# A change to a kernel

A Trainium2 kernel in Tile. Each change is traced through the code before it is run; then its result is given, and at the end why.

## The inputs

From the reference program:

~~~python
kernel_name = 'mk_cond_resid_d4_seqx_r2_8e0f27'
~~~

The reference program's inputs, by name, type and shape:

~~~text
x: float32 [4, 1024, 512]
cond_1024: float32 [4, 512]
L0_cond_Wx: float32 [512, 512]
L0_cond_Wh: float32 [512, 512]
L0_cond_b: float32 [512]
L1_cond_conv_b: float32 [512]
L1_cond_Wp: float32 [512, 128]
L1_cond_bp: float32 [128]
L1_cond_Ws: float32 [512, 64]
L1_cond_bs: float32 [64]
L1_cond_A_log: float32 [64]
L1_cond_dt_log: float32 [64]
L1_cond_Wo: float32 [64, 512]
L1_cond_bo: float32 [512]
L2_cond_Wx: float32 [512, 2048]
L2_cond_Wh: float32 [512, 2048]
L2_cond_b: float32 [2048]
L3_cond_base_layer: float32 [512, 512]
L3_cond_w1: float32 [512, 512]
L3_cond_b1: float32 [512]
L3_cond_w2: float32 [512, 8192]
L3_cond_b2: float32 [8192]
L3_cond_ln_g: float32 [512]
L3_cond_ln_b: float32 [512]
~~~

## The kernel

This version passes the check below.

~~~python
from contextlib import ExitStack
import concourse.bass as bass
import concourse.tile as tile
from concourse import mybir
from concourse._compat import with_exitstack
from concourse.masks import make_identity
F32 = mybir.dt.float32
BF16 = mybir.dt.bfloat16
AF = mybir.ActivationFunctionType
ALU = mybir.AluOpType
PSUM = bass.MemoryType.PSUM
P = 128
B, T, D = 4, 1024, 512
KC = D // P
TC = 32
NCHUNK = T // TC
TOK = TC * B
CT = 32
TAPS = B
NG = 4 * KC
NS = 64
RANK = 8
WR = 2
W2_BUFS = 4
NP = 3
EPS = 1e-5
XBUFS = 3
UNROLL = 12
LOOPED = 25
SERIES = [1.0 / (2 * n + 1) for n in range(1, 8)]
@with_exitstack
def cond_resid_kernel(ctx: ExitStack, tc: tile.TileContext, a: dict, out: bass.AP):
    nc = tc.nc
    ctx.enter_context(tc.manual_schedule())
    const = ctx.enter_context(tc.tile_pool(name="const", bufs=1))
    state = ctx.enter_context(tc.tile_pool(name="state", bufs=1))
    work = ctx.enter_context(tc.tile_pool(name="work", bufs=1))
    small = ctx.enter_context(tc.tile_pool(name="small", bufs=2))
    psum = ctx.enter_context(tc.tile_pool(name="psum", bufs=1, space=PSUM))
    def load(pool, name, shape, src, eng):
        t = pool.tile(shape, F32, name=name, tag=name)
        eng.dma_start(out=t, in_=src)
        return t
    def quads(eng, dst, src):
        for j in range(4):
            eng.dma_start(out=dst[CT * j : CT * (j + 1)], in_=src[j])
    def load_rows(pool, name, src, n, eng):
        t = pool.tile([P, KC, n], F32, name=name, tag=name)
        quads(eng, t, src.rearrange("(j c q) n -> j q c n", j=4, c=KC))
        return t
    def load_vec(pool, name, src, m, eng):
        t = pool.tile([P, m, KC], F32, name=name, tag=name)
        quads(eng, t, src)
        return t
    xin = [state.tile([P, KC, TC, B], F32, name=f"xin{i}", tag=f"xin{i}") for i in range(XBUFS)]
    xw0 = [state.tile([P, KC, TC, B], F32, name=f"xw0{i}", tag=f"xw0{i}") for i in range(2)]
    h0 = [state.tile([P, KC, TC, B], F32, name=f"h0{i}", tag=f"h0{i}") for i in range(2)]
    x2 = [state.tile([P, KC, TC, B], F32, name=f"x2{i}", tag=f"x2{i}") for i in range(2)]
    xw2 = [state.tile([P, 4, KC, TC, B], F32, name=f"xw2{i}", tag=f"xw2{i}") for i in range(2)]
    h2 = [state.tile([P, KC, TC, NP, B], F32, name=f"h2{i}", tag=f"h2{i}") for i in range(2)]
    def turns(n, name, shape):
        return [state.tile(shape, F32, name=f"{name}{i}", tag=f"{name}{i}") for i in range(n)]
    tt2 = [turns(2, f"tt2{m}", [P, 4, 2, B + CT]) for m in range(2)]
    gc = [turns(4, f"gc{m}", [P, 5, 2, B]) for m in range(2)]
    prod = [turns(2, f"prod{m}", [P, 2, 2, B]) for m in range(2)]
    th2 = [turns(4, f"th2{m}", [P, 2, B]) for m in range(2)]
    tt0 = turns(1, "tt0", [P, KC, CT])
    pre0 = turns(2, "pre0", [P, KC, B])
    x1 = state.tile([P, KC, 3 + TC, B], F32, name="x1", tag="x1")
    s1 = state.tile([NS, B], F32, name="s1", tag="s1")
    def load_x(c, src):
        quads(nc.sync, xin[c % XBUFS].rearrange("p c t b -> p c (t b)"),
              src.rearrange("(c q) (j n) -> j q c n", c=KC, j=4))
    columns = lambda name: a[name].rearrange("(c q) j -> j q c", c=KC).unsqueeze(2)
    b0 = load_vec(const, "b0", a["b0"].rearrange("j (c q) -> j q c", q=CT).unsqueeze(2), 1, nc.scalar)
    condT = const.tile([P, KC, B], F32, name="condT", tag="condT")
    quads(nc.scalar, condT, a["condT"].rearrange("(c q) j b -> j q c b", c=KC))
    load_x(0, a["xT"][0])
    wx0 = load_rows(const, "wx0", a["Wx0"], D, nc.sync)
    wh0 = load_rows(const, "wh0", a["Wh0"], D, nc.scalar)
    prep_ctx = ExitStack()
    prep = prep_ctx.enter_context(tc.tile_pool(name="prep", bufs=1))
    vec = load(const, "vec", [P, 4], a["vec"], nc.gpsimd)
    ln_g = load_vec(prep, "ln_g", columns("ln_gT"), 1, nc.gpsimd)
    ln_b = load_vec(prep, "ln_b", columns("ln_bT"), 1, nc.gpsimd)
    bm1 = load(prep, "bm1", [P, KC], a["bm1T"], nc.gpsimd)
    bm2 = load(prep, "bm2", [P, 2, KC, RANK], a["bm2T"], nc.gpsimd)
    conv_b = load_vec(const, "conv_b", columns("conv_bT"), 1, nc.gpsimd)
    bo = load_vec(const, "bo", a["bo"].rearrange("j (c q) -> j q c", q=CT).unsqueeze(2), 1, nc.gpsimd)
    b2 = const.tile([P, 4, KC], F32, name="b2", tag="b2")
    for g in range(4):
        quads(nc.gpsimd, b2[:, g], a["b2"].rearrange("(g j) (c q) -> g j q c", g=4, q=CT)[g])
    load_x(1, a["xT"][1])
    load_x(2, a["xT"][2])
    layer = const.tile([P, B, KC, D], F32, name="layer", tag="layer")
    for c in (1, 0, 2, 3):
        quads(nc.sync, layer[:, c], a["Wh2"].rearrange("(j c q) (g n) -> j c q g n", j=4, c=KC, g=4)[:, c])
    wh2 = [const.tile([P, KC, 4 * D], BF16, name=f"wh2{i}", tag=f"wh2{i}") for i in range(NP)]
    wp = const.tile([P, TAPS, KC, 2 * NS], F32, name="wp", tag="wp")
    quads(nc.sync, wp[:, TAPS - 1], a["Wp"].rearrange("(j c q) n -> j q c n", j=4, c=KC))
    ws = load_rows(const, "ws", a["Ws"], NS, nc.sync)
    wo = load(const, "wo", [NS, D], a["Wo"], nc.sync)
    wx2 = load_rows(const, "wx2", a["Wx2"], 4 * D, nc.sync)
    w1 = layer[:, 1]
    base = layer[:, B - 1]
    w2 = {}
    def load_w2(j):
        n = j % W2_BUFS
        w = layer[:, 2 * (n // 2), 2 * (n % 2) : 2 * (n % 2) + 2].rearrange("p a n -> p (a n)")
        w2[j] = w.rearrange("p (r k n) -> p r k n", r=WR, k=KC)
        nc.sync.dma_start(out=w, in_=a["w2T"][j])
    NW2 = 2 * KC * RANK // WR
    def load_late():
        quads(nc.sync, w1, a["w1"].rearrange("(j c q) n -> j q c n", j=4, c=KC))
        for j in range(W2_BUFS):
            load_w2(j)
        quads(nc.sync, base, a["base"].rearrange("(j c q) n -> j q c n", j=4, c=KC))
    def upper(x):
        return x.bitcast(BF16)[..., 1::2]
    def split(h, n):
        nc.vector.tensor_tensor(h[:, :, n], h[:, :, n - 1], upper(h[:, :, n - 1]), ALU.subtract)
    ident = const.tile([P, P], F32, name="ident", tag="ident")
    make_identity(nc, ident)
    for h in h0:
        nc.vector.memset(h[:, :, TC - 1, :], 0.0)
    nc.vector.tensor_copy(h0[1][:, :, TC - 1, :], condT)
    nc.vector.tensor_scalar(h2[1][:, :, TC - 1, 0, :], condT, 2.0, None, ALU.mult)
    for n in range(1, NP):
        split(h2[1][:, :, TC - 1], n)
    for m in range(2):
        nc.vector.memset(gc[m][0][:, 4], 0.0)
    nc.vector.memset(x1[:, :, 0:3, :], 0.0)
    nc.vector.memset(s1, 0.0)
    acc0 = psum.tile([P, P], F32, name="acc0", tag="acc0")
    acc2 = [psum.tile([P, 2 * P], F32, name=f"acc2{i}", tag=f"acc2{i}") for i in range(2)]
    for t in (acc0, *acc2):
        nc.vector.memset(t, 0.0)
    def softplus_parts(dst, z, n, tag, cut=1):
        def tmp(what):
            return small.tile([NS, n], F32, name=f"{tag}{what}", tag=f"{tag}{what}", bufs=1)
        e, u, w, p = (tmp(x) for x in "euwp")
        v = nc.vector
        jobs = [
            lambda: v.scalar_tensor_tensor(e, z, -1.0, z, ALU.mult, ALU.min),
            lambda: nc.scalar.activation(e, e, AF.Exp),
            lambda: v.tensor_scalar(u, e, 2.0, None, ALU.add),
        ]
        for q in range(cut):
            cols = slice(q * n // cut, (q + 1) * n // cut)
            jobs.append(lambda cols=cols: v.reciprocal(u[:, cols], u[:, cols]))
        jobs += [
            lambda: v.tensor_mul(u, u, e),
            lambda: v.tensor_mul(w, u, u),
            lambda: v.tensor_scalar(p, w, 2.0 * SERIES[-1], None, ALU.mult),
        ]
        for s in SERIES[-2::-1]:
            jobs.append(lambda s=s: v.scalar_tensor_tensor(p, p, 2.0 * s, w, ALU.add, ALU.mult))
        jobs += [
            lambda: v.scalar_tensor_tensor(p, p, 2.0, u, ALU.add, ALU.mult),
            lambda: v.scalar_tensor_tensor(dst, z, 0.0, p, ALU.max, ALU.add),
        ]
        return jobs
    sp = const.tile([NS, 2], F32, name="sp", tag="sp")
    dt = sp[:, 1:2]
    dec1 = const.tile([NS, 1], F32, name="dec1", tag="dec1")
    decay = const.tile([NS, TC], F32, name="decay", tag="decay")
    def prepare_decay():
        for f in softplus_parts(sp, vec[:NS, 2:4], 2, "p"):
            f()
        nc.vector.tensor_mul(dec1, sp[:, 0:1], dt)
        nc.vector.tensor_scalar(dec1, dec1, -1.0, 1.0, ALU.mult, ALU.add)
        nc.vector.tensor_copy(decay, dec1.to_broadcast([NS, TC]))
    def fold_conv():
        whole = wp[:, TAPS - 1]
        ps = bank("pp", [P, 1])
        for k in range(KC):
            nc.tensor.matmul(ps, whole[:, k], conv_b[:, 0, k : k + 1], start=(k == 0), stop=(k == KC - 1))
        nc.vector.tensor_add(vec[:, 0:1], vec[:, 0:1], ps)
        for tap in range(TAPS):
            for k in range(KC):
                nc.gpsimd.tensor_scalar(wp[:, tap, k], whole[:, k], condT[:, k, tap : tap + 1], None, ALU.mult)
    b2s = const.tile([P, 4, KC], F32, name="b2s", tag="b2s")
    def scale_b2():
        nc.vector.tensor_scalar(b2s[:, 0:3], b2[:, 0:3], 0.5, None, ALU.mult)
        nc.vector.tensor_copy(b2s[:, 3], b2[:, 3])
    def split_wh2(k, g):
        w, scale, cols = layer[:, k, g], 0.5 if g == 3 else 0.25, slice(g * D, (g + 1) * D)
        part = [x[:, k, cols] for x in wh2]
        left = xw2[1][:, 2 + g % 2].rearrange("p c t b -> p (c t b)")
        def first():
            nc.scalar.activation(part[0], upper(w), AF.Copy, scale=scale)
            nc.vector.scalar_tensor_tensor(left, w, scale, part[0], ALU.mult, ALU.subtract)
        def second():
            nc.scalar.copy(part[1], upper(left))
            nc.vector.tensor_tensor(part[2], left, part[1], ALU.subtract)
        return first, second
    def bank(name, shape, tag="fill", bufs=2):
        return psum.tile(shape, F32, name=name, tag=tag, bufs=bufs)
    def project(dst, w, x, c0, bias, scale):
        ps = bank("proj", [P, TOK])
        def mm():
            for k in range(KC):
                nc.tensor.matmul(ps, w[:, k, c0 : c0 + P], x[:, k], start=(k == 0), stop=(k == KC - 1))
        def end():
            nc.scalar.activation(dst, ps, AF.Identity, bias=bias, scale=scale)
        return mm, end
    def project0(c, m):
        return project(
            xw0[c % 2][:, m].rearrange("p t b -> p (t b)"), wx0, xin[c % XBUFS], P * m, b0[:, 0, m : m + 1], 1.0
        )
    def project2(c, g, m):
        return project(
            xw2[c % 2][:, g, m].rearrange("p t b -> p (t b)"), wx2, x2[c % 2], g * D + P * m,
            b2s[:, g, m : m + 1], 1.0 if g == 3 else 0.5,
        )
    def rnn_mm(c, t):
        h = h0[c % 2] if t else h0[(c - 1) % 2]
        for k in range(KC):
            for j in range(4):
                nc.tensor.matmul(
                    acc0[CT * j : CT * j + B, :],
                    h[:, k, (t - 1) % TC, :], wh0[:, k, j * P : (j + 1) * P],
                    start=(k == 0), stop=(k == KC - 1),
                )
    def rnn_pre(c, t):
        tt, pre = tt0[0], pre0[t % 2]
        nc.vector.transpose(tt.rearrange("p c b -> p (c b)"), acc0)
        nc.vector.tensor_add(pre, xw0[c % 2][:, :, t, :], tt[:, :, :B])
    def rnn_h(c, t):
        nc.scalar.activation(h0[c % 2][:, :, t, :], pre0[t % 2], AF.Tanh)
    def lstm_mm(c, t, kh, mh, ks=(0, 1)):
        h = h2[c % 2] if t else h2[(c - 1) % 2]
        for k in (2 * kh + x for x in ks):
            parts = upper(h[:, k, (t - 1) % TC].rearrange("p s b -> p (s b)"))
            for n in range(NP):
                w = wh2[n][:, k].rearrange("p (g n) -> p g n", g=4)
                for j in range(4):
                    n0 = P * j + 2 * CT * mh
                    nc.tensor.matmul(
                        acc2[mh][CT * j : CT * j + NP * B, :], parts, w[:, :, n0 : n0 + 2 * CT],
                        start=(k == 0 and n == 0), stop=(k == KC - 1 and n == NP - 1),
                    )
    def lstm_input(c, t, m):
        nc.scalar.copy(tt2[m][t % 2][:, :, :, :B], xw2[c % 2][:, :, 2 * m : 2 * m + 2, t, :])
    class Half:
        def __init__(self, c, t, m):
            self.m, self.tt, self.gc, self.th = m, tt2[m][t % 2], gc[m][t % 4], th2[m][t % 4]
            self.prod, self.c = prod[m][t % 2], gc[m][(t + 1) % 4][:, 4]
            self.out = h2[c % 2][:, 2 * m : 2 * m + 2, t]
        def transpose(self):
            nc.vector.transpose(
                self.tt[:, :, :, B:].rearrange("p g c b -> p (g c) b"), acc2[self.m]
            )
        def sum(self):
            nc.vector.tensor_reduce(
                self.gc[:, :4].rearrange("p g c b -> p (g c) b"),
                self.tt[:, :, :, : (1 + NP) * B].rearrange("p g c (s b) -> p (g c) b s", b=B),
                axis=mybir.AxisListType.X, op=ALU.add,
            )
        def gates(self):
            nc.scalar.activation(self.gc[:, :4], self.gc[:, :4], AF.Tanh)
        def products(self):
            nc.vector.scalar_tensor_tensor(
                self.prod, self.gc[:, 0:2], 1.0, self.gc[:, 3:5], ALU.add, ALU.mult
            )
        def cell(self):
            nc.vector.scalar_tensor_tensor(
                self.c, self.prod[:, 1], 0.5, self.prod[:, 0], ALU.mult, ALU.add
            )
        def tanh(self):
            nc.scalar.activation(self.th, self.c, AF.Tanh, scale=0.5)
        def h(self):
            nc.vector.scalar_tensor_tensor(
                self.out[:, :, 0], self.gc[:, 2], 1.0, self.th, ALU.add, ALU.mult
            )
        def split(self, n):
            split(self.out, n)
    def ssm_jobs(c):
        x, h, po = xin[c % XBUFS], h0[c % 2], {}
        v, act = nc.vector, nc.scalar
        def sm(name):
            return small.tile([NS, TOK], F32, name=name, tag=name, bufs=1)
        jobs = [
            (m // 2, ("gap", "end")[m % 2], lambda m=m: v.tensor_add(x1[:, m, 3:, :], x[:, m], h[:, m]))
            for m in range(KC)
        ]
        pb = bank("pb", [P, 2, TOK], tag="pb", bufs=1)
        def taps(k):
            for tap in range(TAPS):
                nc.tensor.matmul(
                    pb[:, 0, :], wp[:, tap, k], x1[:, k, tap : tap + TC, :],
                    start=(tap == 0 and k == 0), stop=(tap == TAPS - 1 and k == KC - 1),
                )
        def skip():
            for k in range(KC):
                nc.tensor.matmul(
                    pb[:NS, 1, :], ws[:, k], x1[:, k, 3:, :], start=(k == 0), stop=(k == KC - 1)
                )
        cg, z, e, u, w, p = (sm(n) for n in ("cg", "z", "e", "u", "w", "p"))
        bt, vv, y = z, e, w
        v3, y3 = (t.rearrange("p (t b) -> p t b", b=B) for t in (vv, y))
        y_last = y3[:, TC - 1, :]
        jobs += [(1 + k, "pe", lambda k=k: taps(k)) for k in range(KC)]
        jobs.append((5, "pe", skip))
        def turn(n):
            cols = slice(n * TOK // 4, (n + 1) * TOK // 4)
            v.reciprocal(u[:, cols], u[:, cols])
        jobs += [
            (4, "end", lambda: act.activation(z, pb[:NS, 0, :], AF.Identity, bias=vec[:NS, 0:1])),
            (4, "end", lambda: act.activation(e, pb[:NS, 0, :], AF.Abs, bias=vec[:NS, 0:1])),
            (5, "end", lambda: act.activation(e, e, AF.Exp, scale=-1.0)),
            (5, "end", lambda: act.activation(u, e, AF.Copy, bias=2.0)),
            (6, "end", lambda: act.activation(cg, pb[NS:, 0, :], AF.Tanh, bias=vec[NS:, 0:1])),
            (7, "end", lambda: v.tensor_mul(u, u, e)),
            (7, "end", lambda: v.tensor_mul(w, u, u)),
            (7, "end", lambda: act.activation(p, w, AF.Copy, scale=2.0 * SERIES[-1])),
            (12, "end", lambda: act.copy(s1, y_last)),
        ]
        chain = [lambda q=q: v.scalar_tensor_tensor(p, p, 2.0 * q, w, ALU.add, ALU.mult) for q in SERIES[-2::-1]]
        chain += [
            lambda: v.scalar_tensor_tensor(p, p, 2.0, u, ALU.add, ALU.mult),
            lambda: v.scalar_tensor_tensor(bt, z, 0.0, p, ALU.max, ALU.add),
            lambda: v.scalar_tensor_tensor(vv, pb[:NS, 1, :], vec[:NS, 1:2], bt, ALU.add, ALU.mult),
        ]
        for b in range(B):
            chain.append(lambda b=b: v.tensor_tensor_scan(
                y3[:, :, b], decay, v3[:, :, b], s1[:, b : b + 1], ALU.mult, ALU.add
            ))
        chain += [
            lambda: v.scalar_tensor_tensor(y, y, dt, cg, ALU.mult, ALU.mult),
        ]
        place = lambda n: ("gap", "end", "end")[n % 3]
        jobs += [(6 + n // 3, place(n), lambda n=n: turn(n)) for n in range(4)]
        jobs += [(8 + n // 3, place(n), f) for n, f in enumerate(chain)]
        def out_mm():
            po[0] = bank("ssm_out", [P, KC, TOK], tag="po", bufs=1)
            for m in range(KC):
                nc.tensor.matmul(po[0][:, m, :], wo[:, P * m : P * (m + 1)], y, start=True, stop=True)
        def x2_end(m):
            v.scalar_tensor_tensor(
                x2[c % 2][:, m].rearrange("p t b -> p (t b)"), po[0][:, m, :], bo[:, 0, m : m + 1],
                x1[:, m, 3:, :].rearrange("p t b -> p (t b)"), ALU.add, ALU.add,
            )
        jobs += [
            (13, "pe", out_mm),
            *((13 + m // 2, "end", lambda m=m: x2_end(m)) for m in range(KC)),
            (14, "end", lambda: act.copy(x1[:, :, 0:3, :], x1[:, :, TC : TC + 3, :])),
        ]
        return jobs
    hid = prep.tile([P, KC, B], F32, name="hid", tag="hid")
    xab = xw2[1][:, 0:2].rearrange("p g c t b -> p (g c t b)").rearrange(
        "p (h b r) -> p h b r", b=B, r=32
    )
    nc.gpsimd.memset(xab, 0.0)
    xr = w1.rearrange("p k (a r n) -> p (k a) r n", a=2, n=P // 2).rearrange(
        "p (h d) r n -> p h d r n", h=2
    )
    raw = [work.tile([P, D], F32, name=f"raw{i}", tag=x) for i, x in enumerate(("x3", "x4"))]
    for r in raw:
        nc.gpsimd.memset(r, 0.0)
    def adapt_norm():
        nc.vector.tensor_copy(
            xab[:, :, :, :RANK],
            bm2.rearrange("p h k r -> p (h k) r").unsqueeze(2).to_broadcast([P, 2 * KC, B, RANK]),
        )
        ones = xw2[1][:, 2, 0].rearrange("p t b -> p (t b)")
        nc.vector.memset(ones, 1.0 / D)
        ps = bank("pp", [P, KC, B])
        for k in range(KC):
            nc.tensor.matmul(ps[:, 0, :], ones, condT[:, k, :], start=(k == 0), stop=(k == KC - 1))
        mean = prep.tile([P, B], F32, name="mean", tag="mean")
        nc.vector.tensor_copy(mean, ps[:, 0, :])
        xc = prep.tile([P, KC, B], F32, name="xc", tag="xc")
        nc.vector.tensor_tensor(
            xc, condT, mean.unsqueeze(1).to_broadcast([P, KC, B]), ALU.subtract
        )
        sq = prep.tile([P, KC, B], F32, name="sq", tag="sq")
        nc.vector.tensor_mul(sq, xc, xc)
        ps = bank("pp", [P, KC, B])
        for k in range(KC):
            nc.tensor.matmul(ps[:, 0, :], ones, sq[:, k, :], start=(k == 0), stop=(k == KC - 1))
        rstd = prep.tile([P, B], F32, name="rstd", tag="rstd")
        nc.vector.tensor_scalar(rstd, ps[:, 0, :], EPS, None, ALU.add)
        nc.scalar.activation(rstd, rstd, AF.Sqrt)
        nc.vector.reciprocal(rstd, rstd)
        ae = prep.tile([P, KC, B], F32, name="ae", tag="ae")
        nc.vector.tensor_mul(ae, xc, rstd.unsqueeze(1).to_broadcast([P, KC, B]))
        for k in range(KC):
            nc.vector.tensor_scalar(
                ae[:, k], ae[:, k], ln_g[:, 0, k : k + 1], ln_b[:, 0, k : k + 1], ALU.mult, ALU.add
            )
        return ae
    def adapt_hidden():
        ae = adapt_norm()
        ps = bank("pp", [P, P])
        nc.vector.memset(ps, 0.0)
        for k in range(KC):
            w = w1[:, k].rearrange("p (m j q) -> p j m q", j=4, q=CT)
            for j in range(4):
                nc.tensor.matmul(
                    ps[CT * j : CT * j + B, :], ae[:, k, :], w[:, j],
                    start=(k == 0), stop=(k == KC - 1),
                )
        tt = prep.tile([P, KC, CT], F32, name="tth", tag="tth")
        nc.vector.transpose(tt.rearrange("p c b -> p (c b)"), ps)
        nc.vector.tensor_add(hid, tt[:, :, :B], bm1.unsqueeze(2).to_broadcast([P, KC, B]))
        nc.scalar.activation(hid, hid, AF.Gelu)
    def adapt_w2(j):
        half, hd, rg = j // (KC * RANK // WR), j // (RANK // WR) % KC, j % (RANK // WR)
        ps = bank("pp", [P, P // 2])
        for k in range(KC):
            for t in range(4):
                n0 = P // 2 * (t % 2)
                nc.tensor.matmul(
                    ps[CT * t : CT * t + B, :], hid[:, k, :], w2[j][:, t // 2, k, n0 : n0 + P // 2],
                    start=(k == 0), stop=(k == KC - 1),
                )
        for t in range(4):
            nc.vector.tensor_copy(xr[CT * t : CT * t + B, half, hd, rg], ps[CT * t : CT * t + B, :])
        if j + W2_BUFS < NW2:
            load_w2(j + W2_BUFS)
    def adapt_gather(half):
        for t in range(4):
            for g in range(RANK // WR):
                nc.gpsimd.dma_start(
                    out=raw[half].rearrange("(b r) n -> b r n", r=32)[:, WR * g + t // 2].rearrange(
                        "b (d h n) -> b h d n", d=KC, h=2
                    )[:, t % 2],
                    in_=xr[CT * t : CT * t + B, half, :, g],
                )
    xt = [prep.tile([P, D], F32, name=f"xt{i}", tag=f"xt{i}") for i in range(2)]
    turned = [xt[0].rearrange("p (c j q) -> p j c q", j=4, q=CT), xt[1].rearrange("p (j c q) -> p j c q", j=4, q=CT)]
    plain = lambda x: x.rearrange("p (j c q) -> p j c q", j=4, q=CT)
    def adapt_bias(half):
        pt = bank("pt", [P, D])
        for k in range(KC):
            nc.tensor.transpose(
                pt[:, k * P : (k + 1) * P], xab[:, half * KC + k].rearrange("p b r -> p (b r)"), ident
            )
        nc.vector.tensor_copy(turned[half], plain(pt))
    def adapt_sum(half):
        nc.vector.tensor_add(turned[half], turned[half], plain(raw[half]))
    def adapt_layer(b, k):
        r = slice(32 * b, 32 * b + RANK)
        pl = bank("pl", [P, D])
        nc.tensor.matmul(pl, xt[0][r, k * P : (k + 1) * P], xt[1][r], start=True, stop=True)
        nc.vector.tensor_add(layer[:, b, k, :], base[:, k, :], pl)
    def base_identity():
        for c in range(KC):
            for j in range(4):
                n0 = P * j + CT * c
                q = slice(CT * j, CT * (j + 1))
                nc.vector.scalar_tensor_tensor(
                    base[q, c, n0 : n0 + CT], ident[q, q], 2.0, base[q, c, n0 : n0 + CT],
                    ALU.mult, ALU.add,
                )
    early = {(-2, 0): [scale_b2], (-2, 30): [fold_conv], (-1, 0): [adapt_hidden], (0, 0): [base_identity]}
    def at(c, t, f):
        early.setdefault((c, t), []).append(f)
    late = None
    for n in range(4 * KC):
        first, second = split_wh2((1, 0, 2, 3)[n // 4], n % 4)
        t = 4 + 3 * n // 2
        if late:
            at(-2, t, late)
        at(-2, t, first)
        late = second
    at(-2, 29, late)
    at(-2, 30, load_late)
    for j in range(NW2):
        half = j // (NW2 // 2)
        c, t = (-1, 2 * j + 1) if half == 0 else (0, j - NW2 // 2)
        at(c, t, lambda j=j: adapt_w2(j))
        if j % (NW2 // 2) == NW2 // 2 - 1:
            at(c, t, lambda half=half: adapt_gather(half))
    for half in range(2):
        at(-1, 2 + 2 * half, lambda half=half: adapt_bias(half))
        at(0, 19, lambda half=half: adapt_sum(half))
    for b in range(B):
        for k in range(KC):
            at(0, 20 + (b * KC + k) * 3 // 4, lambda b=b, k=k: adapt_layer(b, k))
    def adapt_jobs(c, dst):
        x3 = work.tile([P, KC, B, TC], F32, name="x3", tag="x3")
        ps = bank("ada", [P, D], tag="ada", bufs=1)
        def add(m):
            nc.vector.scalar_tensor_tensor(
                x3[:, m].rearrange("p b t -> p t b"), h2[c % 2][:, m, :, 0], 0.5, x2[c % 2][:, m],
                ALU.mult, ALU.add,
            )
        def mm(k):
            for b in range(B):
                nc.tensor.matmul(
                    ps[TC * b : TC * (b + 1), :], x3[:, k, b, :], layer[:, b, k, :],
                    start=(k == 0), stop=(k == KC - 1),
                )
        def end():
            x4 = work.tile([P, D], F32, name="x4", tag="x4")
            nc.scalar.copy(x4, ps)
            for b in range(B):
                nc.sync.dma_start(out=dst(b), in_=x4[TC * b : TC * (b + 1), :])
        jobs = [(2 + m, "end", lambda m=m: add(m)) for m in range(KC)]
        jobs += [(6 + k, "pe", lambda k=k: mm(k)) for k in range(KC)]
        return jobs + [(5 + KC, "end", end)]
    def do_pass(c, src=None, dst=None, lstm=True, rnn=True, ssm=True, last=False):
        jobs = []
        if dst is not None:
            jobs += adapt_jobs(c - 1, dst)
        if ssm:
            jobs += ssm_jobs(c + 1)
        if src is not None:
            jobs.append((2, "end", lambda: load_x(c + 4, src)))
        if rnn and c + 3 < NCHUNK:
            for m in range(KC):
                mm, end = project0(c + 3, m)
                jobs += [((0, 10, 11, 12)[m], "pe", mm), ((0, 10, 11, 12)[m], "end", end)]
        if ssm:
            for g in range(4):
                for m in range(KC):
                    mm, end = project2(c + 1, g, m)
                    jobs += [(15 + 4 * g + m, "pe", mm), (15 + 4 * g + m, "end", end)]
        def do(t, place):
            for slot, where, f in jobs:
                if (slot, where) == (t, place):
                    f()
        for t in range(TC):
            if lstm:
                A, Bh = Half(c, t, 0), Half(c, t, 1)
                lstm_mm(c, t, 0, 0)
                lstm_mm(c, t, 0, 1, (0,))
                lstm_mm(c, t, 1, 0)
                lstm_mm(c, t, 0, 1, (1,))
                lstm_mm(c, t, 1, 1)
            do(t, "pe")
            if rnn:
                rnn_mm(c + 2, t)
            if lstm:
                A.transpose()
                A.sum()
                Bh.transpose()
                A.gates()
                A.products()
                A.cell()
                Bh.sum()
                A.tanh()
                A.h()
                A.split(1)
                Bh.gates()
                Bh.products()
                A.split(2)
                Bh.cell()
            do(t, "gap")
            if lstm:
                if not (last and t == TC - 1):
                    for m in range(2):
                        lstm_input(c if t + 1 < TC else c + 1, (t + 1) % TC, m)
                Bh.tanh()
                Bh.h()
                Bh.split(1)
                Bh.split(2)
            if rnn:
                rnn_pre(c + 2, t)
                rnn_h(c + 2, t)
            for f in early.pop((c, t), ()) if dst is None else ():
                f()
            do(t, "end")
    for m in range(KC):
        mm, end = project0(0, m)
        mm()
        end()
    prepare_decay()
    do_pass(-2, lstm=False, ssm=False)
    do_pass(-1, src=a["xT"][3], lstm=False)
    for m in range(2):
        lstm_input(0, 0, m)
    do_pass(0, src=a["xT"][4])
    assert not early
    prep_ctx.close()
    def dst(c):
        return lambda b: out[b, bass.ds(c * TC, TC), :]
    with tc.For_i(1, LOOPED, UNROLL) as i:
        for u in range(UNROLL):
            do_pass(
                1 + u, src=a["xT"][bass.ds(i + (u + 4), 1)].rearrange("c p n -> (c p) n"),
                dst=dst(i + (u - 1)),
            )
    for c in range(LOOPED, NCHUNK):
        do_pass(
            c, src=a["xT"][c + 4] if c + 4 < NCHUNK else None, dst=dst(c - 1), rnn=c + 2 < NCHUNK,
            ssm=c + 1 < NCHUNK, last=c + 1 == NCHUNK,
        )
    for _, _, f in adapt_jobs(NCHUNK - 1, dst(NCHUNK - 1)):
        f()
def kernel(**inputs):
    import concourse.bacc as _bacc
    import numpy as _np
    from concourse.bass_utils import run_bass_kernel_spmd as _run
    src = {k: _np.asarray(v) for k, v in inputs.items()}
    def permuted(w):
        n = w.shape[0]
        return w.reshape(n, -1, 4, KC, CT).transpose(0, 1, 3, 2, 4).reshape(n, -1)
    def chunks(v):
        return v.reshape(KC, P).T
    x = src["x"].reshape(B, NCHUNK, TC, KC, P)
    w2 = src["L3_cond_w2"].reshape(KC, P, 2, KC, P, RANK // WR, WR)
    bm2 = src["L3_cond_b2"].reshape(2, KC, P, RANK)
    half = [src["L1_cond_bs"], src["L1_cond_A_log"], src["L1_cond_dt_log"]]
    vec = [src["L1_cond_bp"], *(_np.concatenate([x, _np.zeros_like(x)]) for x in half)]
    laid = {
        "xT": x.transpose(1, 4, 3, 2, 0).reshape(NCHUNK, P, KC * TOK),
        "condT": src["cond_1024"].reshape(B, KC, P).transpose(2, 1, 0),
        "Wx0": permuted(src["L0_cond_Wx"]),
        "Wh0": src["L0_cond_Wh"],
        "b0": src["L0_cond_b"].reshape(KC, P),
        "conv_bT": chunks(src["L1_cond_conv_b"]),
        "Wp": src["L1_cond_Wp"],
        "Ws": src["L1_cond_Ws"],
        "Wo": permuted(src["L1_cond_Wo"]),
        "vec": _np.stack(vec, axis=1),
        "bo": src["L1_cond_bo"].reshape(KC, P),
        "Wx2": permuted(src["L2_cond_Wx"]),
        "Wh2": src["L2_cond_Wh"],
        "b2": src["L2_cond_b"].reshape(NG, P),
        "base": src["L3_cond_base_layer"],
        "w1": src["L3_cond_w1"],
        "bm1T": chunks(src["L3_cond_b1"]),
        "w2T": w2.transpose(2, 3, 5, 1, 6, 0, 4).reshape(2 * KC * RANK // WR, P, WR * KC * P),
        "bm2T": bm2.transpose(2, 0, 1, 3),
        "ln_gT": chunks(src["L3_cond_ln_g"]),
        "ln_bT": chunks(src["L3_cond_ln_b"]),
    }
    nc = _bacc.Bacc("TRN2", target_bir_lowering=False, num_devices=1)
    arrays, args = {}, {}
    for name, v in laid.items():
        v = _np.ascontiguousarray(v)
        arrays[f"in_{name}_dram"] = v
        args[name] = nc.dram_tensor(
            f"in_{name}_dram", v.shape, mybir.dt.from_np(v.dtype), kind="ExternalInput"
        ).ap()
    out = nc.dram_tensor("out_0_dram", (B, T, D), F32, kind="ExternalOutput").ap()
    with tile.TileContext(nc) as tc:
        cond_resid_kernel(tc, args, out)
    r = _run(nc, [arrays], core_ids=[0])
    return r.results[0]["out_0_dram"]
~~~

## The check

Each version is built for the chip and then run in the instruction-level simulator with its race detector on. The run must end, and the outputs must be finite and agree with the reference within bounds. A version can fail by a data race, a semaphore race, a deadlock, NaN or inf, wrong values, a read of memory that it has not written, or a refusal by the build. The simulator fills memory that was never written with NaN and refuses most reads of bytes that still belong to an earlier tile. Tile gives a tile its slot at its first write; tiles of one tag take their slots in the order in which the code first writes them, while other ready work may be reordered; a deadlock over slots is found when the kernel is built. The race detector takes semaphore waits and drains, with what follows from them, as order. Queue order serves between TensorE's matmuls and transposes, except in the row-tile case below; on another engine it does not order a compute instruction's write after an earlier compute instruction's read, whatever the distance. It also counts as data races, when nothing orders them, two engines on one PSUM bank and 32-partition quadrant, reads included; two matmuls from different row tiles of one tiling mode into one bank and quadrant; and two Pool instructions in which different Q7 cores both read or both write the same 16 partitions, the cores being counted from each operand's start partition. A wait on an engine's compute instruction covers its earlier compute instructions. Most reads of SBUF or PSUM bytes last written under another tensor's name are refused, padding included.

## Change 1, to the kernel above

~~~diff
--- before.py
+++ after.py
@@ -15,6 +15,7 @@
 TC = 32
 NCHUNK = T // TC
 TOK = TC * B
+TG = 8
 CT = 32
 TAPS = B
 NG = 4 * KC
@@ -80,7 +81,10 @@
     wh0 = load_rows(const, "wh0", a["Wh0"], D, nc.scalar)
     prep_ctx = ExitStack()
     prep = prep_ctx.enter_context(tc.tile_pool(name="prep", bufs=1))
-    vec = load(const, "vec", [P, 4], a["vec"], nc.gpsimd)
+    vec = const.tile([P, 4], F32, name="vec", tag="vec")
+    nc.gpsimd.dma_start(out=vec[:NS, 0:1], in_=a["vec"][:, 0:1])
+    nc.gpsimd.dma_start(out=vec[NS:, 0:1], in_=a["vec"][:, 1:2])
+    nc.gpsimd.dma_start(out=vec[:NS, 1:4], in_=a["vec"][:, 2:5])
     ln_g = load_vec(prep, "ln_g", columns("ln_gT"), 1, nc.gpsimd)
     ln_b = load_vec(prep, "ln_b", columns("ln_bT"), 1, nc.gpsimd)
     bm1 = load(prep, "bm1", [P, KC], a["bm1T"], nc.gpsimd)
@@ -196,23 +200,35 @@
         return first, second
     def bank(name, shape, tag="fill", bufs=2):
         return psum.tile(shape, F32, name=name, tag=tag, bufs=bufs)
-    def project(dst, w, x, c0, bias, scale):
-        ps = bank("proj", [P, TOK])
+    def tiled(dst, columns, x, first=True, final=True, tiles=4):
+        for j in range(tiles):
+            nc.tensor.matmul(dst[CT * j : CT * (j + 1)], columns(j), x, start=first, stop=final)
+    def project0(c, m):
+        ps = bank("proj0", [P, TOK])
         def mm():
             for k in range(KC):
-                nc.tensor.matmul(ps, w[:, k, c0 : c0 + P], x[:, k], start=(k == 0), stop=(k == KC - 1))
+                tiled(
+                    ps, lambda j: wx0[:, k, P * j + CT * m : P * j + CT * (m + 1)], xin[c % XBUFS][:, k],
+                    k == 0, k == KC - 1,
+                )
         def end():
-            nc.scalar.activation(dst, ps, AF.Identity, bias=bias, scale=scale)
+            nc.scalar.activation(
+                xw0[c % 2][:, m].rearrange("p t b -> p (t b)"), ps, AF.Identity, bias=b0[:, 0, m : m + 1]
+            )
         return mm, end
-    def project0(c, m):
-        return project(
-            xw0[c % 2][:, m].rearrange("p t b -> p (t b)"), wx0, xin[c % XBUFS], P * m, b0[:, 0, m : m + 1], 1.0
+    def input_mm(c, n, k, ps):
+        tok = x2[c % 2][:, k, TG * n : TG * (n + 1), :].rearrange("p t b -> p (t b)")
+        w = wx2[:, k].rearrange("p (g j n) -> p j g n", g=4, j=4)
+        for j in range(4):
+            nc.tensor.matmul(ps[CT * j : CT * (j + 1), :], tok, w[:, j], start=(k == 0), stop=(k == KC - 1))
+    def input_turn(c, n, g, ps):
+        nc.vector.transpose(
+            xw2[c % 2][:, g : g + 2, :, TG * n : TG * (n + 1), :].rearrange("p g c t b -> p (g c) (t b)"),
+            ps[:, g * P : (g + 2) * P],
         )
-    def project2(c, g, m):
-        return project(
-            xw2[c % 2][:, g, m].rearrange("p t b -> p (t b)"), wx2, x2[c % 2], g * D + P * m,
-            b2s[:, g, m : m + 1], 1.0 if g == 3 else 0.5,
-        )
+    def input_bias(c, n, g, m):
+        x = xw2[c % 2][:, g, m, TG * n : TG * (n + 2), :]
+        nc.scalar.activation(x, x, AF.Identity, bias=b2s[:, g, m : m + 1], scale=1.0 if g == 3 else 0.5)
     def rnn_mm(c, t):
         h = h0[c % 2] if t else h0[(c - 1) % 2]
         for k in range(KC):
@@ -287,14 +303,15 @@
         pb = bank("pb", [P, 2, TOK], tag="pb", bufs=1)
         def taps(k):
             for tap in range(TAPS):
-                nc.tensor.matmul(
-                    pb[:, 0, :], wp[:, tap, k], x1[:, k, tap : tap + TC, :],
-                    start=(tap == 0 and k == 0), stop=(tap == TAPS - 1 and k == KC - 1),
+                tiled(
+                    pb[:, 0, :], lambda j: wp[:, tap, k, CT * j : CT * (j + 1)], x1[:, k, tap : tap + TC, :],
+                    tap == 0 and k == 0, tap == TAPS - 1 and k == KC - 1,
                 )
         def skip():
             for k in range(KC):
-                nc.tensor.matmul(
-                    pb[:NS, 1, :], ws[:, k], x1[:, k, 3:, :], start=(k == 0), stop=(k == KC - 1)
+                tiled(
+                    pb[:, 1, :], lambda j: ws[:, k, CT * j : CT * (j + 1)], x1[:, k, 3:, :],
+                    k == 0, k == KC - 1, tiles=NS // CT,
                 )
         cg, z, e, u, w, p = (sm(n) for n in ("cg", "z", "e", "u", "w", "p"))
         bt, vv, y = z, e, w
@@ -335,7 +352,7 @@
         def out_mm():
             po[0] = bank("ssm_out", [P, KC, TOK], tag="po", bufs=1)
             for m in range(KC):
-                nc.tensor.matmul(po[0][:, m, :], wo[:, P * m : P * (m + 1)], y, start=True, stop=True)
+                tiled(po[0][:, m, :], lambda j: wo[:, P * j + CT * m : P * j + CT * (m + 1)], y)
         def x2_end(m):
             v.scalar_tensor_tensor(
                 x2[c % 2][:, m].rearrange("p t b -> p (t b)"), po[0][:, m, :], bo[:, 0, m : m + 1],
@@ -501,7 +518,26 @@
         jobs = [(2 + m, "end", lambda m=m: add(m)) for m in range(KC)]
         jobs += [(6 + k, "pe", lambda k=k: mm(k)) for k in range(KC)]
         return jobs + [(5 + KC, "end", end)]
-    def do_pass(c, src=None, dst=None, lstm=True, rnn=True, ssm=True, last=False):
+    def input_jobs(c):
+        jobs = []
+        for n in range(TC // TG):
+            ps = bank("proj2", [P, D])
+            t = 15 + KC * n
+            jobs += [(t + k, "pe", lambda n=n, k=k, ps=ps: input_mm(c, n, k, ps)) for k in range(KC)]
+            jobs += [
+                (t + KC - 1 + g // 2, "end", lambda n=n, g=g, ps=ps: input_turn(c, n, g, ps)) for g in (0, 2)
+            ]
+        jobs += [
+            (23 + (KC * g + m) // 2, "end", lambda g=g, m=m: input_bias(c, 0, g, m))
+            for g in range(4) for m in range(KC)
+        ]
+        return jobs
+    def late_jobs(c):
+        return [
+            ((KC * g + m) // 2, "end", lambda g=g, m=m: input_bias(c, 2, g, m))
+            for g in range(4) for m in range(KC)
+        ]
+    def do_pass(c, src=None, dst=None, lstm=True, rnn=True, ssm=True, late=True, last=False):
         jobs = []
         if dst is not None:
             jobs += adapt_jobs(c - 1, dst)
@@ -514,10 +550,9 @@
                 mm, end = project0(c + 3, m)
                 jobs += [((0, 10, 11, 12)[m], "pe", mm), ((0, 10, 11, 12)[m], "end", end)]
         if ssm:
-            for g in range(4):
-                for m in range(KC):
-                    mm, end = project2(c + 1, g, m)
-                    jobs += [(15 + 4 * g + m, "pe", mm), (15 + 4 * g + m, "end", end)]
+            jobs += input_jobs(c + 1)
+        if late:
+            jobs += late_jobs(c)
         def do(t, place):
             for slot, where, f in jobs:
                 if (slot, where) == (t, place):
@@ -568,8 +603,8 @@
         mm()
         end()
     prepare_decay()
-    do_pass(-2, lstm=False, ssm=False)
-    do_pass(-1, src=a["xT"][3], lstm=False)
+    do_pass(-2, lstm=False, ssm=False, late=False)
+    do_pass(-1, src=a["xT"][3], lstm=False, late=False)
     for m in range(2):
         lstm_input(0, 0, m)
     do_pass(0, src=a["xT"][4])
@@ -595,29 +630,28 @@
     import numpy as _np
     from concourse.bass_utils import run_bass_kernel_spmd as _run
     src = {k: _np.asarray(v) for k, v in inputs.items()}
-    def permuted(w):
-        n = w.shape[0]
-        return w.reshape(n, -1, 4, KC, CT).transpose(0, 1, 3, 2, 4).reshape(n, -1)
     def chunks(v):
         return v.reshape(KC, P).T
     x = src["x"].reshape(B, NCHUNK, TC, KC, P)
     w2 = src["L3_cond_w2"].reshape(KC, P, 2, KC, P, RANK // WR, WR)
     bm2 = src["L3_cond_b2"].reshape(2, KC, P, RANK)
-    half = [src["L1_cond_bs"], src["L1_cond_A_log"], src["L1_cond_dt_log"]]
-    vec = [src["L1_cond_bp"], *(_np.concatenate([x, _np.zeros_like(x)]) for x in half)]
+    vec = [
+        src["L1_cond_bp"][:NS], src["L1_cond_bp"][NS:], src["L1_cond_bs"],
+        src["L1_cond_A_log"], src["L1_cond_dt_log"],
+    ]
     laid = {
         "xT": x.transpose(1, 4, 3, 2, 0).reshape(NCHUNK, P, KC * TOK),
         "condT": src["cond_1024"].reshape(B, KC, P).transpose(2, 1, 0),
-        "Wx0": permuted(src["L0_cond_Wx"]),
+        "Wx0": src["L0_cond_Wx"],
         "Wh0": src["L0_cond_Wh"],
         "b0": src["L0_cond_b"].reshape(KC, P),
         "conv_bT": chunks(src["L1_cond_conv_b"]),
         "Wp": src["L1_cond_Wp"],
         "Ws": src["L1_cond_Ws"],
-        "Wo": permuted(src["L1_cond_Wo"]),
+        "Wo": src["L1_cond_Wo"],
         "vec": _np.stack(vec, axis=1),
         "bo": src["L1_cond_bo"].reshape(KC, P),
-        "Wx2": permuted(src["L2_cond_Wx"]),
+        "Wx2": src["L2_cond_Wx"],
         "Wh2": src["L2_cond_Wh"],
         "b2": src["L2_cond_b"].reshape(NG, P),
         "base": src["L3_cond_base_layer"],
~~~

### Trace

1. The diff, hunk by hunk.
 - `TG = 8` is new: 8 time steps, or 32 tokens.
 - `vec` is filled by three DMAs from a [64, 5] source.
 - `project` is gone. `tiled` issues matmuls with 32-partition outputs, and `project0` uses it on unpermuted `wx0`.
 - `project2` becomes `input_mm`, `input_turn` and `input_bias`: tokens are stationary, the output goes to a [P, 512] bank of tag `fill`, and a VectorE transpose into `xw2` is followed by an in-place bias.
 - `taps`, `skip` and `out_mm` use `tiled` into `pb` and `po`.
 - `input_jobs` and `late_jobs` place the work, and `do_pass` gains `late`.
 - The first two passes set `late=False`. The host no longer permutes Wx0, Wo and Wx2.

2. `vec`. The host stacks bp[:64], bp[64:], bs, A_log and dt_log as columns 0 to 4. The DMAs give `vec[:NS, 0]`=bp low, `vec[NS:, 0]`=bp high and `vec[:NS, 1:4]`=bs, A_log, dt_log. Is an unwritten byte read? `vec[NS:, 1:4]` stays unwritten. The readers are `vec[:NS, 2:4]`, `vec[:, 0:1]`, `vec[:NS, 0:1]`, `vec[NS:, 0:1]` and `vec[:NS, 1:2]`, and none touches those bytes. Closed.

3. Permutation. The old host code sent column j*128+c*32+q to c*128+j*32+q. The old slice `P*m` with M=128 thus held original column 128j+32m+q at output partition 32j+q. The new slice `P * j + CT * m` written to `dst[CT*j:CT*(j+1)]` gives the same feature there. For m=1, j=2, columns 288..319 land on partitions 64..95. `wo` uses the same formula. `taps` and `skip` cut consecutive 32-column blocks, so their values are unchanged.

4. Accumulation bits. `tiled` gives each j its own `start`. Could tile j+1's start clear tile j? The Trainium skill's PSUM page states that the clear covers the bank times the quadrants written, and each j is exactly one quadrant. In `pb`, `skip` starts at slot 5 in quadrants 0 and 1, after `taps(3)` at slot 4 has closed its group; data survives a clear of bits. In `po`, each start/stop group is one matmul, so nothing is added later. All operands start at SBUF partition 0, so there is one row position; different column tiles may share a bank. Closed.

5. `input_mm`. `tok` is [128, 32], and `w[:, j]` is [128, 4, 128], so N=512 fp32, exactly one bank. The output is `ps[32j:32j+32, :]`: partition 32j+token, column g*128+c*32+q. The K order of `x2` and `load_rows` is unchanged.

6. `input_turn`. For g=2 the input is `ps[:, 256:512]`, eight 32x32 blocks. The output view has (g c)=8 with step 128, since g's step 512 equals 4*128, and (t b)=32 contiguous. Block (g,c) on quadrant j becomes partition 32j+q, token 4t+b, which is the `xw2` layout. VectorE may read PSUM at four bytes, and the destination is SBUF. `Half.transpose` has the same operand form, and the block counts agree (256=8*32).

7. Bias timing. Half 0 covers steps 0..15, at slots 23..30. Is the data turned by then? n=0 turns at slots 18 and 19; n=1 at 22 (g=0,1) and 23 (g=2,3). The first biases at slot 23 are g=0, m=0,1, and g=2 is biased at 27. The first reader is `lstm_input(c+1, 0)` at slot 31 of the pass; closed. Half 2 covers steps 16..31: turns fall at 26, 27, 30 and 31, biases at slots 0..7 of the next pass, and the reader of step 16 runs at slot 15. Each element gets one bias, with scale 0.5 or 1.0 as before. Pass 31 still has `late=True`, with data from pass 30. Passes -2 and -1 skip it, and pass 0 biases `xw2[0]` written in pass -1.

8. Buffer parity. In pass c, the late bias and LSTM use `xw2[c%2]`, while the turns write `xw2[(c+1)%2]`. In the loop c=1+u, with 12 per trip, so parity repeats on both trips. `x2` is read until slot 30 and in `add` at slots 2..5 two passes on, before its overwrite at 13. The scratch uses of `xw2[1]` (`left`, `xab`, `ones`) end in passes -2 and -1; the first turn there is at (0, 18).

9. PSUM space. acc0 1, acc2 2, fill 2, pb 1, po 1, ada 1: eight banks, as before; [P, D] is still one bank.

10. `fill` slots, steady state. n=0 holds a slot from 15 to the end of 19, n=1 from 19 to the end of 23, n=2 from 23 to 27, n=3 from 27 to 31. Two are held only within slots 19, 23 and 27. `project0` uses slots 0, 10, 11 and 12, outside these. Closed for passes from 1 on.

11. `fill` slots, pass -1. Early work runs before `do(t, "end")`. `adapt_w2(9)` sits at (-1, 19). There n=0 still awaits `input_turn(0, 0, 2, ps)`, and n=1 was first written at slot 19's "pe". A `pp` tile needs a third slot ahead, in code order, of the turn that frees one. The same happens at (-1, 23) and (-1, 27), and with `pl` at (0, 23) and (0, 27). Is this a deadlock?

12. The dependencies. `pp`'s first matmul waits for the release of n=0, which waits for the g=2 turn. That turn reads only the finished n=0 bank and writes `xw2[0]`; it needs nothing from `adapt_w2(9)`, whose outputs go to `xr`. So there is no data cycle. A cycle arises only if VectorE must run the `pp` copies before the turn because they come first in the code. By the stated allocation rule, only first writes of one tag keep code order, and other ready work may be reordered. The turn is not a first write of `fill` and is ready. It may pass the blocked copies, free the slot and let `pp` in. The meaning of `tc.manual_schedule()` is not printed; strict emission order there would make this a build deadlock.

13. First-write order within the tag stays satisfiable: proj2 n=1 at 19, then `pp` after n=0's release. At 23 n=2 follows the `pp` of slot 21, whose copies are complete, and the `pp` at 23 follows n=1's release. `pl` at (0, 23) likewise waits for n=1's turn, which depends on no `pl`.

14. Weighing. Values, bits, bounds and timing all close. The one serious risk is the third `fill` tile at (-1, 19), closed by the independent `input_turn(0, 0, 2, ps)` being ready to move ahead. If emission order is strict, that same place fails at build as a slot deadlock. The forecast is a narrow pass.

Verdict before the run: it passes the check (chance of passing: 54 in 100).

### Result

The version deadlocked.

~~~text
DeadlockException: Deadlock detected!
Tile pp_2011 (needed by I-2012, InstMatmult from kernel.py::431) is waiting for a slot of tag 'fill' of pool 'psum' (bufs=2); all of that tag's slots are held by proj2_1149, proj2_1150.
If the tiles on a line above must be live at the same time, raise bufs= for their tag or give some of them another tag.
  line 674, in kernel: with tile.TileContext(nc) as tc:
~~~

## Trying a fix

Step 11 found it: `pp_2011` is the third `fill` tile, while `proj2_1149` and `proj2_1150` hold both slots. The turn releasing one sits in "end", behind `early`. Moving both turns to "gap" puts each release ahead of `pp` in pass -1 and `pl` in pass 0.

~~~diff
--- before.py
+++ after.py
@@ -526,5 +526,5 @@
             jobs += [(t + k, "pe", lambda n=n, k=k, ps=ps: input_mm(c, n, k, ps)) for k in range(KC)]
             jobs += [
-                (t + KC - 1 + g // 2, "end", lambda n=n, g=g, ps=ps: input_turn(c, n, g, ps)) for g in (0, 2)
+                (t + KC - 1 + g // 2, "gap", lambda n=n, g=g, ps=ps: input_turn(c, n, g, ps)) for g in (0, 2)
             ]
         jobs += [
~~~

At slots 19, 23 and 27 the "gap" turn now frees a bank before `early` writes `pp` or `pl`, so two `fill` slots suffice. The last `input_mm` of a tile still precedes its turns in "pe", and the biases still follow in "end". No space is added. The remaining risk is a fault in the new column tiles, transposes or values that the build deadlock hid; none appears in the code, so a pass is likely. Chance of passing: 86 in 100.

The patched version passed the check.

The run confirms that emitting both turns in "gap", before `early`, lets `fill` live with two slots, and that no second fault was hidden; the patched version was not run on a chip. The patch cures the fault and keeps every part of the change. It gives up only placement: in every pass with these jobs the turns now stand before `Bh.tanh()`, `Bh.h()` and `rnn_pre` in code order, wherever that pass has them (pass -1 runs no `Half`). The same edit mends the `pl` places.

## Why change 1 failed

The deciding rule is that a release emitted after the request for a further slot of its tag does not serve that request here. It comes from the message, read with `tc.manual_schedule()`: the later turn was not moved ahead to free the slot. What that call does is not printed.

Before the change, each `proj` tile in `do_pass` was written in "pe" and read in "end" of the same slot. At most one was held when `early` ran, which left the second slot of `fill` to `pp` or `pl`.

On a chip. The build stops while the instructions are being ordered, so no program exists and nothing reaches a chip.

The trace in hindsight. Step 11 reached the right place, (-1, 19), with the right tiles. Step 12 went wrong: "It may pass the blocked copies, free the slot and let `pp` in." It took the general allowance that other ready work may be reordered and assumed it applied here, while naming `tc.manual_schedule()` as unprinted. The absence of a data cycle did not close the question, since emission order alone can make the cycle. The body of `do_pass` shows that order.

Step 13 falls with it: "stays satisfiable" holds only if the turn moves ahead. Step 14 calls the risk closed on the strength of the same move. The same overlap recurs at (-1, 23), (-1, 27), (0, 23) and (0, 27), as step 11 listed; the run stopped before showing those. Step 10's count for steady state stands. In the patched version two input tiles still share `fill` within a slot, but one is released before `early` asks.

To carry over. When a change makes tiles of a shared tag live across several slots in a manually scheduled kernel, walk every other user of the tag in emission order, one-off early work included, and check that a release is emitted before each request beyond `bufs`. Do not count on reordering to supply it.
